# A change to a kernel

A Trainium2 kernel in raw Bass. Each change is traced through the code before it is run; then its result is given, and at the end why.

## The reference

~~~python
import numpy as np
import jax
import jax.numpy as jnp
def _softmax(x, axis=-1):
    return jax.nn.softmax(x, axis=axis)
def _gelu(x):
    return jax.nn.gelu(x, approximate=True)
def _silu(x):
    return jax.nn.silu(x)
def _sigmoid(x):
    return jax.nn.sigmoid(x)
def _layernorm(x, axis=-1, eps=1e-05):
    m = jnp.mean(x, axis=axis, keepdims=True)
    v = jnp.var(x, axis=axis, keepdims=True)
    return (x - m) / jnp.sqrt(v + eps)
def _scatter_add(tgt, idx, src, axis=0):
    return tgt.at[idx].add(src)
def _segment_sum(src, seg, n):
    return jax.ops.segment_sum(src, seg, n)
kernel_name = 'mk_recurrent_d1_jaxref_r4_74a9dc'
def setup_inputs(seed: int=0):
    np.random.seed(seed)
    _w = jnp.asarray
    def _L0_attn_setup():
        import jax, jax.numpy as jnp
        import numpy as np
        D_MODEL = 256
        N_HEADS = 16
        D_LATENT = 64
        HEAD_DIM = D_MODEL // N_HEADS
        def apply_rope(x):
            B, T, H, D = x.shape
            inv_freq = 1.0 / 10000.0 ** (jnp.arange(0, D, 2, dtype=jnp.float32) / D)
            t = jnp.arange(T, dtype=jnp.float32)
            freqs = t[:, None] * inv_freq[None, :]
            sin_f = jnp.sin(freqs)[None, :, None, :]
            cos_f = jnp.cos(freqs)[None, :, None, :]
            x1, x2 = jnp.split(x, 2, axis=-1)
            return jnp.concatenate([x1 * cos_f - x2 * sin_f, x1 * sin_f + x2 * cos_f], axis=-1)
        key = jax.random.key(seed)
        ks = jax.random.split(key, 10)
        B, T = (4, 1024)
        s = lambda fan_in: 1.0 / np.sqrt(fan_in)
        return {'x': jax.random.normal(ks[0], (B, T, D_MODEL), dtype=jnp.float32), 'Wq': jax.random.normal(ks[1], (D_MODEL, D_MODEL), dtype=jnp.float32) * s(D_MODEL), 'bq': jnp.zeros((D_MODEL,), jnp.float32), 'Wdown': jax.random.normal(ks[2], (D_MODEL, D_LATENT), dtype=jnp.float32) * s(D_MODEL), 'bdown': jnp.zeros((D_LATENT,), jnp.float32), 'Wup': jax.random.normal(ks[3], (D_LATENT, 2 * D_MODEL), dtype=jnp.float32) * s(D_LATENT), 'bup': jnp.zeros((2 * D_MODEL,), jnp.float32), 'Wout': jax.random.normal(ks[4], (D_MODEL, D_MODEL), dtype=jnp.float32) * s(D_MODEL), 'bout': jnp.zeros((D_MODEL,), jnp.float32)}
    _L0_attn_in = _L0_attn_setup()
    def _L0_ffn_setup():
        import jax, jax.numpy as jnp
        import numpy as np
        NUM_HEADS = 16
        TOP_K = 2
        key = jax.random.key(seed)
        ks = jax.random.split(key, 5)
        B, S, D, E = (4, 512, 256, 8)
        scale = 0.02
        return {'x': jax.random.normal(ks[0], (B, S, D), dtype=jnp.float32), 'W_qkv': jax.random.normal(ks[1], (D, 3 * D), dtype=jnp.float32) * scale, 'b_qkv': jnp.zeros((3 * D,), dtype=jnp.float32), 'W_gate': jax.random.normal(ks[2], (D, E), dtype=jnp.float32) * scale, 'b_gate': jnp.zeros((E,), dtype=jnp.float32), 'W_experts': jax.random.normal(ks[3], (E, D, D), dtype=jnp.float32) * scale, 'b_experts': jnp.zeros((E, D), dtype=jnp.float32)}
    _L0_ffn_in = _L0_ffn_setup()
    _d = {'L0_attn_x': _L0_attn_in['x'], 'L0_attn_Wq': _L0_attn_in['Wq'], 'L0_attn_bq': _L0_attn_in['bq'], 'L0_attn_Wdown': _L0_attn_in['Wdown'], 'L0_attn_bdown': _L0_attn_in['bdown'], 'L0_attn_Wup': _L0_attn_in['Wup'], 'L0_attn_bup': _L0_attn_in['bup'], 'L0_attn_Wout': _L0_attn_in['Wout'], 'L0_attn_bout': _L0_attn_in['bout'], 'L0_ffn_W_qkv': _L0_ffn_in['W_qkv'], 'L0_ffn_b_qkv': _L0_ffn_in['b_qkv'], 'L0_ffn_W_gate': _L0_ffn_in['W_gate'], 'L0_ffn_b_gate': _L0_ffn_in['b_gate'], 'L0_ffn_W_experts': _L0_ffn_in['W_experts'], 'L0_ffn_b_experts': _L0_ffn_in['b_experts']}
    _x0 = _d['L0_attn_x']
    _d['L0_attn_x'] = jax.random.normal(jax.random.fold_in(jax.random.key(seed), 1), (8, 512, 256), dtype=_x0.dtype)
    del _x0
    return _d
def reference(L0_attn_x, L0_attn_Wq, L0_attn_bq, L0_attn_Wdown, L0_attn_bdown, L0_attn_Wup, L0_attn_bup, L0_attn_Wout, L0_attn_bout, L0_ffn_W_qkv, L0_ffn_b_qkv, L0_ffn_W_gate, L0_ffn_b_gate, L0_ffn_W_experts, L0_ffn_b_experts):
    def _L0_attn_ref(x, Wq, bq, Wdown, bdown, Wup, bup, Wout, bout):
        import jax, jax.numpy as jnp
        import numpy as np
        D_MODEL = 256
        N_HEADS = 16
        D_LATENT = 64
        HEAD_DIM = D_MODEL // N_HEADS
        def apply_rope(x):
            B, T, H, D = x.shape
            inv_freq = 1.0 / 10000.0 ** (jnp.arange(0, D, 2, dtype=jnp.float32) / D)
            t = jnp.arange(T, dtype=jnp.float32)
            freqs = t[:, None] * inv_freq[None, :]
            sin_f = jnp.sin(freqs)[None, :, None, :]
            cos_f = jnp.cos(freqs)[None, :, None, :]
            x1, x2 = jnp.split(x, 2, axis=-1)
            return jnp.concatenate([x1 * cos_f - x2 * sin_f, x1 * sin_f + x2 * cos_f], axis=-1)
        B, T, D = x.shape
        H, Dh = (N_HEADS, HEAD_DIM)
        q = x @ Wq + bq
        kv_latent = x @ Wdown + bdown
        kv = kv_latent @ Wup + bup
        q = q.reshape(B, T, H, Dh)
        kv = kv.reshape(B, T, H, 2 * Dh)
        k, v = jnp.split(kv, 2, axis=-1)
        q = apply_rope(q)
        k = apply_rope(k)
        att = jnp.einsum('bthd,btgd->bthg', q, k) / jnp.sqrt(jnp.float32(Dh))
        att = jax.nn.softmax(att, axis=-1)
        out = jnp.einsum('bthg,btgd->bthd', att, v)
        out = out.reshape(B, T, D)
        return out @ Wout + bout
    def _L0_ffn_ref(x, W_qkv, b_qkv, W_gate, b_gate, W_experts, b_experts):
        import jax, jax.numpy as jnp
        import numpy as np
        NUM_HEADS = 16
        TOP_K = 2
        B, S, D = x.shape
        H = NUM_HEADS
        hd = D // H
        E = W_gate.shape[-1]
        qkv = (x @ W_qkv + b_qkv).reshape(B, S, 3, H, hd)
        q, k, v = (qkv[:, :, 0], qkv[:, :, 1], qkv[:, :, 2])
        attn = jnp.einsum('bqhd,bkhd->bhqk', q, k) / jnp.sqrt(jnp.asarray(hd, x.dtype))
        attn = jax.nn.softmax(attn, axis=-1)
        attn_out = jnp.einsum('bhqk,bkhd->bqhd', attn, v).reshape(B, S, D)
        gate = jax.nn.softmax(x @ W_gate + b_gate, axis=-1)
        top_g, top_i = jax.lax.top_k(gate, TOP_K)
        combine = jnp.sum(jax.nn.one_hot(top_i, E, dtype=x.dtype) * top_g[..., None], axis=2)
        expert_out = jnp.einsum('bsd,edf->bsef', x, W_experts) + b_experts
        moe_out = jnp.einsum('bsef,bse->bsf', expert_out, combine)
        return attn_out + moe_out
    x = L0_attn_x
    xn = _layernorm(x, axis=-1)
    s = _L0_attn_ref(xn, L0_attn_Wq, L0_attn_bq, L0_attn_Wdown, L0_attn_bdown, L0_attn_Wup, L0_attn_bup, L0_attn_Wout, L0_attn_bout)
    g = _silu(_L0_ffn_ref(xn, L0_ffn_W_qkv, L0_ffn_b_qkv, L0_ffn_W_gate, L0_ffn_b_gate, L0_ffn_W_experts, L0_ffn_b_experts))
    x = x + s * g
    return x
_drawn_inputs = setup_inputs
def setup_inputs(seed=0):
    import zlib
    import numpy as np
    out = dict(_drawn_inputs(seed))
    spreads = {'L0_attn_bq': (0.0, 0.8),
     'L0_attn_bdown': (0.0, 0.8),
     'L0_attn_bup': (0.0, 0.8),
     'L0_attn_bout': (0.0, 0.8),
     'L0_ffn_b_qkv': (0.0, 0.419),
     'L0_ffn_b_gate': (0.0, 0.8),
     'L0_ffn_b_experts': (0.0, 0.8)}
    factors = {'L0_attn_Wq': 3.16, 'L0_ffn_W_qkv': 8.0, 'L0_ffn_W_gate': 3.948, 'L0_ffn_W_experts': 3.573}
    for name, (base, spread) in spreads.items():
        noise = np.random.default_rng([zlib.crc32(name.encode()), seed]).standard_normal(out[name].shape)
        drawn = base * np.exp(spread * noise) if base else spread * noise
        out[name] = jnp.asarray(drawn.astype(out[name].dtype))
    for name, factor in factors.items():
        out[name] = (out[name] * factor).astype(out[name].dtype)
    return out
~~~

## The kernel

This version passes the check below. Parts that the changes do not touch are left out, as marked.

~~~python
from contextlib import ExitStack
import concourse.bass as bass
from concourse import mybir
ALU = mybir.AluOpType
ACT = mybir.ActivationFunctionType
AX = mybir.AxisListType.X
F32 = mybir.dt.float32
F32R = mybir.dt.float32r
BF16 = mybir.dt.bfloat16
U32 = mybir.dt.uint32
P = 128
EPS = 1e-5
SLOTS = 16
GROUP = 4
# ... lines 15 to 19 left out
def wait(engine, semaphore, count):
    if not isinstance(count, int) or count > 0:
        engine.wait_ge(semaphore, count)
def wait_apart(engine, passed, semaphore, count):
    wait(engine, semaphore, count)
    if not isinstance(count, int):
# ... lines 26 to 33 stand in the diff
        early = "max"
    if nxt:
        if s == 15:
            early = "latent"
        late = {2: "xT", 3: "xT", 4: "xT", 5: "xT", 6: "qk", 7: "qk", 9: "v", 10: "v", 11: "v", 12: "v",
                13: "qk", 14: "qk", 15: "gateT"}.get(s)
    return early, late
def build(nc, x, Wq, bq, Wdown, bdown, Wup, bup, Wout, bout, W_qkv, b_qkv, W_gate, b_gate, W_experts, b_experts, out):
    B, T, D = x.shape
    E = W_gate.shape[1]
    L = Wdown.shape[1]
    H = 16
    DH = D // H
    TILES = T // P
    CH = D // P
    HC = H // CH
    assert (TILES, CH, H, E, 2 * L, GROUP) == (4, 2, 16, 8, P, 4) and B % 2 == 0
    ROWS = PRODUCTS * DH + 3
# ... lines 52 to 56 left out
    pieces = [(QK, 512), (VG, D + E), (DD, 2 * L), (MQ, D)] + [(EX + 512 * e, 512) for e in range(E // 2)] + [(WO, D)]
    BQ, BUP, BVG, BOUT = 0, D, 3 * D, 4 * D + E
    NB = BOUT + D
    with ExitStack() as ctx:
        def sb(name, shape, dt=F32):
            return ctx.enter_context(nc.sbuf_tensor(name, shape, dt))
# ... lines 63 to 66 left out
        w_hi = sb("w_hi", [P, CH, NW], F32R)
        w_lo = sb("w_lo", [P, CH, NW], F32R)
# ... lines 69 to 71 left out
        eb = rows[0:4 * E, 0:D]
        cT = rows[0:4 * E, D:D + T]
        bias = rows[4 * E:4 * E + 2, 0:NB]
# ... lines 75 to 83 left out
        ident = sb("ident", [P, P])
# ... lines 85 to 95 left out
        xT_hi = sb("xT_hi", [P, 2, CH, T], F32R)
        xT_lo = sb("xT_lo", [P, 2, CH, T], F32R)
        parts = sb("parts", [P, 2, 3, T], BF16)
        rest = sb("rest", [P, T])
        q_stack = sb("q_stack", [ROWS, H, T], BF16)
        k_stack = sb("k_stack", [ROWS, H, T], BF16)
        v_one = sb("v_one", [P, 2, TILES, H, DH + 1])
        logits = sb("logits", [P, TILES, E])
        gsum = sb("gsum", [P, TILES])
        gshift = sb("gshift", [P, TILES, E])
        gate = sb("gate", [P, TILES, E])
# ... lines 107 to 109 left out
        pick = sb("pick", [P, 2, TILES, E])
        combine = sb("combine", [P, 2, TILES, E])
        c_hi = sb("c_hi", [P, TILES, E], F32R)
        c_parts = sb("c_parts", [P, TILES, 4, E])
        latent = sb("latent", [P, T], F32R)
        negmax = sb("negmax", [P, 2, 16])
        mrest = sb("mrest", [16, P])
        mparts = sb("mparts", [16, 2, 3, P], BF16)
        av = sb("av", [P, T])
# ... lines 119 to 125 stand in the diff
        mmax = sb("mmax", [P, H])
        msum = sb("msum", [P, H])
        mrec = sb("mrec", [P, 2, H])
        mo = sb("mo", [P, D])
        moT_hi = sb("moT_hi", [P, CH, P], F32R)
# ... lines 131 to 137 stand in the diff
        p_av = bank("p_av", [P, T])
        p_moe = bank("p_moe", [P, 2, D])
        p_mla = bank("p_mla", [P, 2 * D])
# ... lines 141 to 153 stand in the diff
        stacked = [sem("stacked0"), sem("stacked1")]
        mrows = [sem("mrows0"), sem("mrows1")]
        xfin_loaded = [sem("xfin_loaded0"), sem("xfin_loaded1")]
# ... lines 157 to 160 left out
        def weight_views(w, start, width):
            if start != QK:
                return [(w[:, :, start:start + width], stage[:, :, start:start + width])]
            return [(w[:, c, QK:QK + width].rearrange("p (k d h) -> p k d h", d=DH, h=HC),
                     stage[:, c, QK:QK + width].rearrange("p (k h d) -> p k d h", d=DH, h=HC)) for c in range(CH)]
# ... lines 166 to 169 left out
        def bias_views(to, src):
            return ([(to[:, BQ:BUP], src[:, BQ:BUP]), (to[:, BVG:NB], src[:, BVG:NB])]
                    + up_views(to[:, BUP:BVG], src[:, BUP:BVG]))
        def batches(engine, slot):
# ... lines 174 to 177 left out
            with engine.Fori(0, (B - 2) // 2) as i:
                for par in (1, 0):
# ... lines 180 to 189 left out
        def _(sp):
            def sp_wait(semaphore, count):
                wait_apart(sp, S["sp_passed"], semaphore, count)
            def load_weights():
# ... lines 194 to 223 left out
                for r in range(4):
                    sp.dma_start(eb_stage[E * r:E * r + E, :], b_experts).then_inc(w_loaded[-1], 16)
            def stack(c, b):
                sp_wait(S["part3_done"], 4 * b + 2 * c + 2)
# ... lines 228 to 232 left out
            def slot(b, s, par, prev, body, nxt):
# ... lines 234 to 244 left out
                if s % 4 == 2 and (nxt if s == 14 else body):
# ... lines 246 to 248 left out
                    for r in range(3):
                        row = PRODUCTS * DH + r
                        sp.dma_start(q_stack[row:row + 1, GROUP * g:GROUP * g + GROUP, :], mparts[:, g % 2, r, :]).then_inc(mrows[g % 2], 16)
                if prev and 5 <= s <= 8:
                    t = s - 5
                    sp_wait(S["res_done"], 4 * (b - 1) + t + 1)
# ... lines 255 to 257 left out
            sp.dma_start(eb[2 * E:4 * E, :].bitcast(F32), eb_low[2 * E:4 * E, :].bitcast(F32)).then_inc(S["eb_ready"], 16)
            sp.wait_ge(S["blo_done"], 1)
            sp.dma_start(bias[1:2, :].bitcast(F32), bias_low[1:2, :].bitcast(F32)).then_inc(S["eb_ready"], 16)
            batches(sp, slot)
            for p in range(2):
                sp.wait_ge(stored[p], 16 * 2 * B)
        @block.tensor
        def _(pe):
            def front_bank_free(b, s, late, prev, body, nxt):
                at, name = s, front_bank_users(s, prev, body, nxt)[0] if late else None
                while at > 0 and not name:
                    at -= 1
                    name = next((user for user in reversed(front_bank_users(at, prev, body, nxt)) if user), None)
                if not name:
                    if isinstance(b, int) and b == -1:
                        return
                    if isinstance(b, int) and b == B:
                        pe.wait_ge(S["attn_out"], TILES * B - 1)
                    else:
                        pe.wait_ge(S["cT_done"], b + 1)
                    return
# ... lines 279 to 285 stand in the diff
                    "v": ("logits_out", 4 * (b + 1) + at - 8),
                    "latent": ("lat_lo_done", b + 2),
                    "gateT": ("cT_done", b + 2),
                }[name]
                wait(pe, S[semaphore], count)
            def split_matmul(to, xs, ws, done, column=None):
                n = 0
                for c in range(CH):
                    for i, j in ((0, 0), (0, 1), (1, 0)):
                        last = pe.matmul(to, xs(c)[i], ws(c)[j], start=(n == 0), stop=(column is None and n == 3 * CH - 1))
                        n += 1
                if column is not None:
                    last = pe.matmul(to, ones, bias[:, column:column + to.shape[-1]], start=False, stop=True)
                last.then_inc(S[done], 1)
            def weights(start, width):
                return lambda c: (w_hi[:, c, start:start + width], w_lo[:, c, start:start + width])
            def x_tile(par, t):
                return lambda c: (xT_hi[:, par, c, P * t:P * t + P], xT_lo[:, par, c, P * t:P * t + P])
            def x_row(par):
                return lambda c: (xT_hi[:, par, c, :], xT_lo[:, par, c, :])
            def scores_t(b, g, kt, s, i):
                n = 64 * b + 4 * s + i
                wait(pe, S["exp_done"], n - 1)
                h = GROUP * g + i
                pe.matmul(p2[i % 2][:, :], k_stack[:, h, P * kt:P * kt + P], q_stack[:, h, :],
                          start=True, stop=True).then_inc(S["st_done"], 1)
            def max_scores(u, g, i, qt):
                wait(pe, S["max_done"], 4 * u + qt - 1)
                h = GROUP * g + i
                pe.matmul(p1[qt % 2][:, :], q_stack[0:PRODUCTS * DH, h, P * qt:P * qt + P], k_stack[0:PRODUCTS * DH, h, :],
                          start=True, stop=True).then_inc(S["max_scores_done"], 1)
            def front(b, s, par, name):
                b1, par1 = b + 1, 1 - par
                if name == "attn":
                    wait(pe, S["av_out"], 4 * b + s // 4)
# ... lines 321 to 331 stand in the diff
                    pe.transpose(p_front[0:16, 0:P], negmax[:, g % 2, :], ident[:]).then_inc(S["maxT_done"], 1)
                if name == "xT":
                    t = s - 2
                    wait(pe, S["xn_done"], 4 * b1 + t + 1)
                    for c in range(CH):
                        last = pe.transpose(p_front[:, P * c:P * c + P], x_in[:, t, P * c:P * c + P], ident[:])
                    last.then_inc(S["xT_done"], 1)
                if name == "qk":
                    i = QK_SLOT[s]
                    start = QK + (i % 2) * D + (i // 2) * P
                    if i == 0:
                        wait(pe, S["xlo_done"], 4 * b1 + 4)
                        wait(pe, S["xhi_done"], 4 * b1 + 4)
                    split_matmul(p_front[:, :], weights(start, P), x_row(par1), "qk_done")
                if name == "v":
                    split_matmul(p_front[:, 0:D + E], x_tile(par1, s - 9), weights(VG, D + E), "v_done", BVG)
                if name == "latent":
                    split_matmul(p_front[:, :], weights(DD, 2 * L), x_row(par1), "latent_done")
                if name == "gateT":
                    wait(pe, S["cparts_done"], 2 * (b1 + 1))
                    for t in range(TILES):
# ... lines 353 to 369 stand in the diff
            def values(b, s, par):
                t, j = ((s - 1) // 4) % 4, (s - 1) % 4
                wait(pe, S["exp_done"], 4 * (16 * b + s))
# ... lines 373 to 376 left out
                for i in range(GROUP):
                    last = pe.matmul(p_av[32 * i:32 * i + DH + 1, :], v_one[:, par, j, GROUP * t + i, :],
                                     probs[:, (s - 1) % 2, i, :], start=(j == 0), stop=(j == 3))
                last.then_inc(S["av_done"], 1)
            def slot(b, s, par, prev, body, nxt):
# ... lines 382 to 385 left out
                early, late = front_bank_users(s, prev, body, nxt)
                if there and mi == 0 and mg in (0, 2):
                    wait(pe, stacked[mg // 2], STACKED * (b + 1 + (1 if mg == 0 else 0)))
                if body:
                    if j == 0:
                        wait(pe, mrows[t % 2], 48 * (2 * b + t // 2 + 1))
                    if s == 0 and isinstance(b, int) and b == 0:
# ... lines 393 to 395 left out
                if there:
                    max_scores(u, mg, mi, 0)
                    max_scores(u, mg, mi, 1)
# ... lines 399 to 406 stand in the diff
                    scores_t(b, t, j, s, 2)
                    scores_t(b, t, j, s, 3)
                if j == 0 and body:
                    wait(pe, S["mq_out"], tile + 1)
                    if s == 0:
                        wait(pe, S["lat_lo_done"], b + 1)
                    pe.matmul(p_mla[:, :], latent[:, P * t:P * t + P], up_hi[:], start=True, stop=False)
                    pe.matmul(p_mla[:, :], latent[:, P * t:P * t + P], up_lo[:], start=False, stop=False)
                    pe.matmul(p_mla[:, :], ones, bias[:, BUP:BUP + 2 * D], start=False, stop=True).then_inc(S["mkv_done"], 1)
# ... lines 416 to 418 left out
                if body:
                    wait(pe, S["scaled_done"], 2 * n)
                    split_matmul(p_moe[:].rearrange("p e f -> p (e f)"), x_tile(par, t), weights(EX + 512 * j, 512), "moe_done")
                if late:
                    front_bank_free(b, s, True, prev, body, nxt)
                    front(b, s, par, late)
# ... lines 425 to 430 stand in the diff
            pe.wait_ge(S["eb_ready"], 32)
            pe.wait_ge(S["ones_out"], 1)
            pe.wait_ge(S["ones_done"], 1)
# ... lines 434 to 437 left out
        def _(act):
            def exponentials(b, s, par, i):
                n = 64 * b + 4 * s + i
                wait(act, S["st_done"], n + 1)
                if i == 0:
                    wait(act, S["av_done"], 16 * b + s - 1)
# ... lines 444 to 455 stand in the diff
                    wait(act, S["maxT_done"], n + 1)
                    wait(act, mrows[g % 2], 48 * (2 * b + (s // 4 + 1) // 2))
                    act.activation(mparts[:, g % 2, 0, :], p_front[0:16, 0:P], ACT.Copy).then_inc(S["m1_done"], 1)
                if name == "xT":
# ... lines 460 to 464 left out
                    act.activation(xT_hi[:, par1, :, P * t:P * t + P], p_front[:, 0:D].rearrange("p (c n) -> p c n", c=CH),
                                   ACT.Copy).then_inc(S["xhi_done"], 1)
                if name == "qk":
# ... lines 468 to 474 left out
                    act.activation(parts[:, i % 2, 0, :], p_front[:, :], ACT.Identity, bias=bqk[:, i:i + 1]).then_inc(S["part1_done"], 1)
                if name == "v":
# ... lines 477 to 480 left out
                    act.activation(v_one[:, par1, t, :, 0:DH], p_front[:, 0:D].rearrange("p (h d) -> p h d", h=H),
                                   ACT.Copy).then_inc(S["v_out"], 1)
                    if t == 0:
                        wait(act, S["gshift_done"], b1)
                    act.activation(logits[:, t, :], p_front[:, D:D + E], ACT.Copy).then_inc(S["logits_out"], 1)
                if name == "latent":
                    wait(act, S["latent_done"], b1 + 1)
                    wait(act, S["mkv_done"], 4 * b1)
                    act.activation(latent[:], p_front[:, :], ACT.Identity, bias=bdd[:, 0:1]).then_inc(S["lat_hi_done"], 1)
                if name == "gateT":
                    wait(act, S["gateT_done"], b1 + 1)
                    act.activation(cT, p_front[0:4 * E, :], ACT.Copy).then_inc(S["cT_done"], 1)
            def slot(b, s, par, prev, body, nxt):
                t, j = s // 4, s % 4
                n = 16 * b + s
                tile = 4 * b + t
                early, late = front_bank_users(s, prev, body, nxt)
                if body:
                    exponentials(b, s, par, 0)
                    exponentials(b, s, par, 1)
                if nxt and s - 1 in QK_SLOT:
                    i = QK_SLOT[s - 1]
                    wait(act, S["rest_done"], 4 * (b + 1) + i + 1)
                    act.activation(parts[:, i % 2, 1, :], rest[:], ACT.Copy).then_inc(S["part2_done"], 1)
                if j == 1 and (prev if t <= 1 else body):
                    wait(act, S["moT_done"], tile - 1)
                    wait(act, S["wo_done"], tile - 2)
                    act.activation(moT_hi[:], p_mla[:, 0:D].rearrange("p (c n) -> p c n", c=CH), ACT.Copy).then_inc(S["mohi_done"], 1)
                if j == 2 and (prev if t <= 1 else body):
# ... lines 510 to 514 left out
                    act.activation(s_mla[:, (t - 2) % 4, :], p_mla[:, 0:D], ACT.Copy).then_inc(S["s_out"], 1)
                if j == 0 and (prev if t == 0 else body):
                    wait(act, S["av_done"], n)
                    wait(act, S["attnT_done"], 4 * b + t - 1)
                    act.activation(av[:], p_av[:, :], ACT.Copy).then_inc(S["av_out"], 1)
                if early:
                    front(b, s, par, early)
                if body:
                    exponentials(b, s, par, 2)
                    exponentials(b, s, par, 3)
                if j == 0 and body:
                    wait(act, S["mkv_done"], tile + 1)
                    wait(act, S["value_products"], 2 * tile - 2)
                    act.activation(mkv[:, t % 2].rearrange("p r n -> p (r n)"), p_mla[:, :], ACT.Copy).then_inc(S["mkv_out"], 1)
                if body:
# ... lines 530 to 537 stand in the diff
                if j == 3 and body:
                    wait(act, S["mshift_done"], tile + 1)
                    act.activation(msc[:, t % 2], msc[:, t % 2], ACT.Exp, scale=SCALE).then_inc(S["mexp_done"], 1)
                if s == 13 and nxt:
                    wait(act, S["gshift_done"], b + 2)
                    act.activation(gate[:], gshift[:], ACT.Exp).then_inc(S["gexp_done"], 1)
                if prev and 4 <= s <= 7:
# ... lines 545 to 551 stand in the diff
                        wait(act, S["shift_done"], b + 2)
                    act.activation(x_in[:, k, :], x_in[:, k, :], ACT.Identity, bias=shift[:, 1, k:k + 1],
                                   scale=rstd[:, k:k + 1]).then_inc(S["xn_done"], 1)
                if j == 3 and (nxt if t == 3 else body):
                    wait(act, S["mq_done"], tile + 2)
                    wait(act, S["score_products"], 2 * tile + 2)
                    act.activation(mq[:], p_mla[:, 0:D], ACT.Copy).then_inc(S["mq_out"], 1)
            for n, (start, width) in enumerate(pieces):
                two = start in (VG, DD) or EX <= start < WO
                act.wait_ge(w_loaded[n], 32 if two else 16)
                for to, src in weight_views(w_hi, start, width):
                    last = act.activation(to, src, ACT.Copy)
                last.then_inc(S["whi_done"], 1)
            act.wait_ge(w_loaded[-2], 32)
            for to, src in up_views(up_hi[:], up_stage):
                last = act.activation(to, src, ACT.Copy)
            last.then_inc(S["whi_done"], 1)
            act.wait_ge(w_loaded[-1], 64)
            act.activation(eb, eb_stage, ACT.Copy).then_inc(S["whi_done"], 1)
            act.wait_ge(S["bias_loaded"], 16 * 11)
            for to, src in bias_views(bias, bias_stage):
                last = act.activation(to, src, ACT.Copy)
            last.then_inc(S["bhi_done"], 1)
            batches(act, slot)
        @block.vector
        def _(dve):
# ... lines 578 to 586 left out
            def sum_scores(tile, m, lo):
                wait(dve, S["score_products"], 2 * tile + lo + 1)
                if lo == 0:
                    wait(dve, S["value_products"], 2 * tile - 2)
                dve.tensor_reduce(msc[:, m, 8 * lo:8 * lo + 8, :].rearrange("p h g -> p (h g)"),
                                  prod[:, 1 - lo, :].rearrange("p (a d) -> p a d", d=DH), AX, ALU.add).then_inc(S["scores_reduced"], 1)
            def sum_values(tile, lo):
                wait(dve, S["value_products"], 2 * tile + lo + 1)
                if lo == 0:
                    wait(dve, S["moT_done"], tile)
                dve.tensor_reduce(mo[:, P * lo:P * lo + P], prod[:, lo, :].rearrange("p (a g) -> p a g", g=H),
                                  AX, ALU.add).then_inc(S["values_reduced"], 1)
            def front(b, s, par, name):
                b1, par1 = b + 1, 1 - par
                if name == "attn":
# ... lines 602 to 608 left out
                    if s == 5:
                        wait(dve, S["z_ready"], b)
# ... lines 611 to 613 left out
                if name == "max":
                    g = (s // 4 + 1) % 4
                    n = 4 * b + s // 4 + 1
                    wait(dve, S["m1_done"], n + 1)
                    wait(dve, S["m3_done"], n)
                    dve.tensor_tensor(mrest[:], p_front[0:16, 0:P], mparts[:, g % 2, 0, :], ALU.subtract).then_inc(S["mrest_done"], 1)
# ... lines 620 to 629 left out
                if name == "qk":
# ... lines 631 to 634 left out
                    dve.scalar_tensor_tensor(out=rest[:], in0=p_front[:, :], scalar=bqk[:, i:i + 1], in1=parts[:, i % 2, 0, :],
                                             op0=ALU.add, op1=ALU.subtract).then_inc(S["rest_done"], 1)
                if name == "latent":
                    wait(dve, S["lat_hi_done"], b1 + 1)
                    dve.scalar_tensor_tensor(out=latent[L:P, :], in0=p_front[L:P, :], scalar=bdd[L:P, 0:1],
                                             in1=latent[L:P, :].bitcast(F32), op0=ALU.add, op1=ALU.subtract).then_inc(S["lat_lo_done"], 1)
            def gate_softmax(b1):
# ... lines 642 to 645 left out
                dve.tensor_tensor(gshift[:], logits[:], gsum[:].unsqueeze(2).broadcast_to([P, TILES, E]), ALU.subtract).then_inc(S["gshift_done"], 1)
            def gate_top(b, b1, par1):
                wait(dve, S["gexp_done"], b1 + 1)
                dve.tensor_reduce(gsum[:], gate[:], AX, ALU.add).then_inc(S["gsum_done"], 1)
# ... lines 650 to 652 left out
                dve.tensor_tensor(gate[:], gate[:], gsum[:].unsqueeze(2).broadcast_to([P, TILES, E]), ALU.mult).then_inc(S["gate_done"], 1)
# ... lines 654 to 662 left out
                for k in range(2):
                    dve.tensor_tensor(pick[:, k, :, :], iota[:], topf[:, :, k:k + 1].broadcast_to([P, TILES, E]), ALU.is_equal).then_inc(S["pick_done"], 1)
                wait(dve, S["pick_done"], 2 * (b1 + 1))
                dve.tensor_tensor(pick[:, 0, :, :], pick[:, 0, :, :], pick[:, 1, :, :], ALU.add).then_inc(S["picks_done"], 1)
# ... lines 667 to 670 left out
                wait(dve, S["gateT_done"], b1)
# ... lines 672 to 674 left out
                dve.tensor_copy(c_parts[:, :, 0::2, :], c_hi[:].bitcast(F32).unsqueeze(2).broadcast_to(both)).then_inc(S["cparts_done"], 1)
                dve.tensor_tensor(c_parts[:, :, 1::2, :], combine[:, par1, :, :].unsqueeze(2).broadcast_to(both),
                                  c_hi[:].bitcast(F32).unsqueeze(2).broadcast_to(both), ALU.subtract).then_inc(S["cparts_done"], 1)
            def slot(b, s, par, prev, body, nxt):
# ... lines 679 to 684 left out
                early, late = front_bank_users(s, prev, body, nxt)
# ... lines 686 to 688 left out
                if early:
                    front(b, s, par, early)
                if j == 0 and (prev if t == 0 else body):
                    wait(dve, S["mexp_done"], tile)
                    dve.tensor_reduce(msum[:], msc[:, (t - 1) % 2], AX, ALU.add).then_inc(S["msum_done"], 1)
                if j == 0 and two_before:
                    sum_values(tile - 2, 1)
                if j == 0 and (prev if t == 0 else body):
                    wait(dve, S["msum_done"], tile)
                    wait(dve, S["mo_out"], tile - 2)
                    dve.reciprocal(mrec[:, (t - 1) % 2, :], msum[:]).then_inc(S["mrec_done"], 1)
                if j == 0 and two_before:
                    wait(dve, S["values_reduced"], 2 * tile - 2)
                    wait(dve, S["mrec_done"], tile - 1)
                    dve.tensor_tensor(mo[:].rearrange("p (h d) -> p h d", h=H), mo[:].rearrange("p (h d) -> p h d", h=H),
                                      mrec[:, t % 2, :].unsqueeze(2).broadcast_to([P, H, DH]), ALU.mult).then_inc(S["mo_out"], 1)
                if j == 1 and two_before:
                    wait(dve, S["mohi_done"], tile - 1)
                    wait(dve, S["wo_done"], tile - 2)
# ... lines 708 to 714 stand in the diff
                    sum_scores(tile, t % 2, 1)
                    wait(dve, S["scores_reduced"], 2 * tile + 2)
                    dve.tensor_reduce(mmax[:], msc[:, t % 2], AX, ALU.max).then_inc(S["mmax_done"], 1)
# ... lines 718 to 722 left out
                if late:
                    front(b, s, par, late)
                if nxt and s == 0:
# ... lines 726 to 730 left out
                    wait_apart(dve, S["dve_passed"], S["ve_done"], b1)
                    wait_apart(dve, S["dve_passed"], S["neg_done"], b1)
# ... lines 733 to 736 left out
                if s == 14 and nxt:
                    gate_top(b, b1, par1)
                if prev and 4 <= s <= 7:
# ... lines 740 to 746 stand in the diff
                    dve.scalar_tensor_tensor(out=th[:, f % 2, :], in0=th[:, f % 2, :], scalar=0.5, in1=s_mla[:, f, :],
                                             op0=ALU.mult, op1=ALU.mult).then_inc(S["w_done"], 1)
            dve.memset(p_av[:, :], 0.0).then_inc(S["av_zeroed"], 1)
            for n, (start, width) in enumerate(pieces):
                dve.wait_ge(S["whi_done"], n + 1)
                for (to, src), (high, _) in zip(weight_views(w_lo, start, width), weight_views(w_hi, start, width)):
                    last = dve.tensor_tensor(to, src, high.bitcast(F32), ALU.subtract)
                last.then_inc(S["wlo_done"], 1)
            dve.wait_ge(S["whi_done"], len(pieces) + 1)
            for (to, src), (high, _) in zip(up_views(up_lo[:], up_stage), up_views(up_hi[:], up_stage)):
                last = dve.tensor_tensor(to, src, high.bitcast(F32), ALU.subtract)
            last.then_inc(S["wlo_done"], 1)
            dve.wait_ge(S["whi_done"], len(pieces) + 2)
            dve.tensor_tensor(eb_low, eb_stage, eb.bitcast(F32), ALU.subtract).then_inc(S["eblo_done"], 1)
            dve.wait_ge(S["bias_loaded"], 16 * 11)
            dve.wait_ge(S["consts_done"], 1)
            dve.tensor_scalar(ones, ident[4 * E:4 * E + 2, :], 0.0, 1.0, ALU.mult, ALU.add).then_inc(S["ones_out"], 1)
            dve.wait_ge(S["bhi_done"], 1)
            for (to, src), (high, _) in zip(bias_views(bias_low, bias_stage), bias_views(bias, bias_stage)):
                last = dve.tensor_tensor(to, src, high.bitcast(F32), ALU.subtract)
            last.then_inc(S["blo_done"], 1)
            dve.wait_ge(S["iota_done"], 1)
            batches(dve, slot)
        @block.gpsimd
        def _(pool):
            def score_product(tile, m, lo):
# ... lines 773 to 777 left out
                pool.tensor_tensor(prod[:, 1 - lo, :].rearrange("p (h g d) -> p h g d", h=8, g=H),
                                   mq[:].rearrange("p (h d) -> p h d", h=H)[:, heads, :].unsqueeze(2).broadcast_to(shape),
                                   mkv[:, m, 0, :].rearrange("p (g d) -> p g d", g=H).unsqueeze(1).broadcast_to(shape),
                                   ALU.mult).then_inc(S["score_products"], 1)
            def value_product(tile, m, lo, body):
                heads = slice(8 * lo, 8 * lo + 8)
                shape = [P, 8, H, H]
                if lo == 0:
                    wait(pool, S["mexp_done"], tile + 1)
                if lo == 0 or body:
                    wait(pool, S["scores_reduced"], 2 * tile + 2 + lo)
                else:
                    wait(pool, S["values_reduced"], 2 * tile)
                pool.tensor_tensor(prod[:, lo, :].rearrange("p (h d g) -> p h d g", h=8, d=H),
# ... lines 792 to 813 stand in the diff
                    pool.tensor_scalar(vareps[:], meanvar[:, :, 1], EPS, None, ALU.add).then_inc(S["ve_done"], 1)
                    wait(pool, S["ve_done"], b1 + 1)
                    wait(pool, S["xn_done"], 4 * b1)
                    pool.tensor_tensor(rstd[:], vareps[:], half[:], ALU.pow).then_inc(S["rstd_done"], 1)
                    wait_apart(pool, S["pool_passed"], S["shift_done"], b1)
                    pool.tensor_scalar(shift[:, 0, :], meanvar[:, :, 0], -1.0, None, ALU.mult).then_inc(S["neg_done"], 1)
                    wait(pool, S["rstd_done"], b1 + 1)
                    wait(pool, S["neg_done"], b1 + 1)
                    pool.tensor_tensor(shift[:, 1, :], shift[:, 0, :], rstd[:], ALU.mult).then_inc(S["shift_done"], 1)
                if nxt and s - 1 in QK_SLOT:
                    i = QK_SLOT[s - 1]
                    wait(pool, S["part2_done"], 4 * b1 + i + 1)
                    pool.tensor_tensor(parts[:, i % 2, 2, :], rest[:], parts[:, i % 2, 1, :], ALU.subtract).then_inc(S["part3_done"], 1)
                if j == 0 and before:
                    value_product(tile - 1, (t - 1) % 2, 0, body)
                if j in (1, 2) and body:
                    score_product(tile, t % 2, j - 1)
                if j == 3 and before:
# ... lines 832 to 839 stand in the diff
                    wait(pool, xfin_loaded[f % 2], 16 * (2 * (b - 1) + f // 2 + 1))
                    pool.tensor_tensor(x_fin[:, f % 2, :], th[:, f % 2, :], x_fin[:, f % 2, :], ALU.add).then_inc(S["res_done"], 1)
            pool.memset(ident[:], 0.0).then_inc(S["ident_zeroed"], 1)
            pool.wait_ge(S["ident_zeroed"], 1)
            pool.affine_select(out=ident[:], in_=ident[:], compare_op=ALU.not_equal, fill=1.0, base=0,
                               pattern=[[-1, P]], channel_multiplier=1).then_inc(S["consts_done"], 1)
            pool.memset(half[:], -0.5).then_inc(S["half_done"], 1)
            pool.iota(iota[:], pattern=[[0, TILES], [1, E]], base=0, channel_multiplier=0,
                      allow_small_or_imprecise_dtypes=True).then_inc(S["iota_done"], 1)
# ... lines 849 to 851 left out
            pool.memset(k_stack[PRODUCTS * DH:ROWS, :, :], 1.0).then_inc(S["ones_done"], 1)
            pool.wait_ge(S["ones_done"], 1)
            pool.wait_ge(S["half_done"], 1)
# ... lines 855 to 871 left out
~~~

## The check

Each version is built for the chip and then run in the instruction-level simulator with its race detector on. The run must end, and the outputs must be finite and agree with the reference within bounds. A version can fail by a data race, a semaphore race, a deadlock, NaN or inf, wrong values, a read of memory that it has not written, or a refusal by the build. The simulator fills memory that was never written with NaN and refuses most reads of bytes that still belong to an earlier tile.

## Change 1, to the kernel above

~~~diff
--- before.py
+++ after.py
@@ -26,8 +26,6 @@
         engine.sem_inc(passed, 1)
 def front_bank_users(s, prev, body, nxt):
     early = late = None
-    if s % 4 == 0 and body:
-        early = "bias"
     if s % 4 == 1 and (prev if s == 1 else body):
         early = "attn"
     if s % 4 == 2 and (nxt if s == 14 else body):
@@ -119,7 +117,8 @@
         arec = sb("arec", [P, TILES, GROUP])
         attn = sb("attn", [P, TILES, D])
         scaled = sb("scaled", [P, 2, D])
-        z = sb("z", [P, 2, TILES, D])
+        acc = sb("acc", [P, 2, 2, D])
+        z = sb("z", [P, TILES, D])
         mq = sb("mq", [P, D])
         mkv = sb("mkv", [P, 2, 2, D])
         msc = sb("msc", [P, 2, H, H])
@@ -131,7 +130,7 @@
         moT_lo = sb("moT_lo", [P, CH, P], F32R)
         s_mla = sb("s_mla", [P, TILES, D])
         th = sb("th", [P, 2, D])
-        bias_stage = z[4 * E:4 * E + 2].rearrange("p a t d -> p (a t d)")[:, 0:NB]
+        bias_stage = q_stack[4 * E:4 * E + 2].rearrange("r h t -> r (h t)")[:, 2 * NB:4 * NB].bitcast(F32)
         bias_low = q_stack[4 * E:4 * E + 2].rearrange("r h t -> r (h t)")[:, 0:2 * NB].bitcast(F32R)
         p1 = [bank(f"p1_{i}", [P, T]) for i in range(2)]
         p2 = [bank(f"p2_{i}", [P, T]) for i in range(2)]
@@ -141,13 +140,13 @@
         p_front = bank("p_front", [P, T])
         names = """st_done max_scores_done av_done moe_done mq_done mkv_done moT_done wo_done xT_done qk_done v_done latent_done
             gateT_done bias_done maxT_done attnT_done
-            exp_done part1_done part2_done xhi_done lat_hi_done gexp_done cT_done z_begun mexp_done mohi_done m1_done
+            exp_done part1_done part2_done xhi_done lat_hi_done gexp_done cT_done mexp_done mohi_done m1_done
             av_out tanh_done scaled_done whi_done
             max_done stats_done meanvar_done xn_done xlo_done rest_done v_out logits_out gmax_done gshift_done gsum_done grec_done
             gate_done top_done topi_done topf_done pick_done picks_done combine_done chi_done clo_done cparts_done
             lat_lo_done mrest_done m2_done m3_done arec_done attn_out mq_out mkv_out scores_reduced values_reduced mmax_done mshift_done msum_done
             mrec_done mo_out molo_done s_out g_done w_done wlo_done eblo_done bhi_done blo_done ones_out av_zeroed
-            score_products value_products moe_one moe_added ve_done rstd_done neg_done shift_done part3_done z_ready res_done consts_done ident_zeroed iota_done half_done ones_done
+            score_products value_products z_half z_merged moe_added ve_done rstd_done neg_done shift_done part3_done z_ready res_done consts_done ident_zeroed iota_done half_done ones_done
             x_loaded dve_passed pool_passed sp_passed vones_done eb_ready bias_loaded""".split()
         S = {n: sem(n) for n in names}
         w_loaded = [sem(f"w_loaded{n}") for n in range(len(pieces) + 2)]
@@ -279,7 +278,6 @@
                 t = at // 4
                 semaphore, count = {
                     "attn": ("attn_out", 4 * b + t),
-                    "bias": ("z_begun", 4 * b + t + 1),
                     "max": ("mrest_done", 4 * b + t + 2),
                     "xT": ("xlo_done", 4 * (b + 1) + at - 1),
                     "qk": ("rest_done", 4 * (b + 1) + QK_SLOT.get(at, 0) + 1),
@@ -321,11 +319,6 @@
                     for qt in range(TILES):
                         last = pe.transpose(p_front[:, P * qt:P * qt + P], av[:, P * qt:P * qt + P], ident[:])
                     last.then_inc(S["attnT_done"], 1)
-                if name == "bias":
-                    if s == 0:
-                        wait(pe, S["cT_done"], b + 1)
-                    t = s // 4
-                    pe.matmul(p_front[:, 0:D], cT[:, P * t:P * t + P], eb, start=True, stop=True).then_inc(S["bias_done"], 1)
                 if name == "max":
                     g = (s // 4 + 1) % 4
                     wait(pe, S["max_done"], 16 * (4 * b + s // 4 + 2))
@@ -353,17 +346,24 @@
                         last = pe.transpose(p_front[0:4 * E, P * t:P * t + P],
                                             c_parts[:, t, :, :].rearrange("p r e -> p (r e)"), ident[:])
                     last.then_inc(S["gateT_done"], 1)
-            def mla_early(b, t, j, body):
+            def mla_early(b, t, j, prev, body):
                 tile = 4 * b + t
                 if j == 1:
-                    wait(pe, S["mo_out"], tile - 1)
                     wait(pe, S["mkv_out"], tile + 1 if body else TILES * B)
                     if not body:
                         wait(pe, S["s_out"], tile - 2)
-                    for c in range(CH):
-                        last = pe.transpose(p_mla[:, P * c:P * c + P], mo[:, P * c:P * c + P], ident[:])
-                    last.then_inc(S["moT_done"], 1)
+                    if prev if t == 0 else body:
+                        if isinstance(b, int) or t != 0:
+                            wait(pe, S["cT_done"], b + 1 if t else b)
+                        bt = (t - 1) % 4
+                        pe.matmul(p_mla[:, D:2 * D], cT[:, P * bt:P * bt + P], eb, start=True, stop=True).then_inc(S["bias_done"], 1)
+                    if prev if t <= 1 else body:
+                        wait(pe, S["mo_out"], tile - 1)
+                        for c in range(CH):
+                            last = pe.transpose(p_mla[:, P * c:P * c + P], mo[:, P * c:P * c + P], ident[:])
+                        last.then_inc(S["moT_done"], 1)
                 if j == 2:
+                    wait(pe, S["z_half"], tile if body else TILES * B)
                     wait(pe, S["molo_done"], tile - 1)
                     wait(pe, S["mohi_done"], tile - 1)
                     split_matmul(p_mla[:, 0:D], lambda c: (moT_hi[:, c, :], moT_lo[:, c, :]), weights(WO, D), "wo_done", BOUT)
@@ -399,8 +399,8 @@
                 if early:
                     front_bank_free(b, s, False, prev, body, nxt)
                     front(b, s, par, early)
-                if j in (1, 2) and (prev if t <= 1 else body):
-                    mla_early(b, t, j, body)
+                if (j == 1 and ((prev if t == 0 else body) or (prev and t == 1))) or (j == 2 and (prev if t <= 1 else body)):
+                    mla_early(b, t, j, prev, body)
                 if prev if s == 0 else body:
                     values(b, s, 1 - par if s == 0 else par)
                 if body:
@@ -425,6 +425,7 @@
                 if j == 3 and (nxt if t == 3 else body):
                     wait(pe, S["s_out"], tile - 1)
                     wait(pe, S["mkv_out"], tile + 1)
+                    wait(pe, S["z_half"], tile)
                     split_matmul(p_mla[:, 0:D], x_tile(1 - par, 0) if t == 3 else x_tile(par, t + 1), weights(MQ, D), "mq_done", BQ)
             pe.wait_ge(S["consts_done"], 1)
             pe.wait_ge(S["wlo_done"], len(pieces) + 1)
@@ -444,12 +445,6 @@
                 act.activation(probs[:, s % 2, i, :], p2[i % 2][:, :], ACT.Exp, scale=SCALE).then_inc(S["exp_done"], 1)
             def front(b, s, par, name):
                 b1, par1 = b + 1, 1 - par
-                if name == "bias":
-                    t = s // 4
-                    wait(act, S["bias_done"], 4 * b + t + 1)
-                    if s == 0:
-                        wait(act, S["g_done"], 4 * (b - 1))
-                    act.activation(z[:, par, t, :], p_front[:, 0:D], ACT.Copy).then_inc(S["z_begun"], 1)
                 if name == "max":
                     g = (s // 4 + 1) % 4
                     n = 4 * b + s // 4 + 1
@@ -530,8 +525,11 @@
                     wait(act, S["moe_done"], n + 1)
                     for k in range(2):
                         e = 2 * j + k
-                        wait(act, S["moe_added" if k else "moe_one"], n)
-                        act.activation(scaled[:, k, :], p_moe[:, k, :], ACT.Copy,
+                        if k == 0 and j == 0:
+                            wait(act, S["z_merged"], tile - 1)
+                        elif k == 0:
+                            wait(act, S["moe_added"], 3 * tile + j - 1)
+                        act.activation(acc[:, t % 2, k, :] if j == 0 else scaled[:, k, :], p_moe[:, k, :], ACT.Copy,
                                        scale=combine[:, par, t, e:e + 1]).then_inc(S["scaled_done"], 1)
                 if late:
                     front(b, s, par, late)
@@ -545,7 +543,7 @@
                     f = s - 4
                     wait(act, S["z_ready"], b)
                     wait(act, S["res_done"], 4 * (b - 1) + max(f - 1, 0))
-                    act.activation(th[:, f % 2, :], z[:, 1 - par, f, :], ACT.Tanh, scale=0.5).then_inc(S["tanh_done"], 1)
+                    act.activation(th[:, f % 2, :], z[:, f, :], ACT.Tanh, scale=0.5).then_inc(S["tanh_done"], 1)
                 if nxt and 1 <= s <= 4:
                     k = s - 1
                     if k == 0:
@@ -708,7 +706,17 @@
                     dve.tensor_tensor(moT_lo[:], p_mla[:, 0:D].rearrange("p (c n) -> p c n", c=CH), moT_hi[:].bitcast(F32),
                                       ALU.subtract).then_inc(S["molo_done"], 1)
                 if j == 1 and (prev if t == 0 else body):
+                    wait(dve, S["moe_added"], 3 * tile)
+                    wait(dve, S["bias_done"], tile)
+                    if t == 0:
+                        wait(dve, S["g_done"], 4 * (b - 1))
+                    else:
+                        wait(dve, S["g_done"], tile - 4)
+                    zt = z[:, (t - 1) % 4, :]
+                    dve.tensor_tensor(zt, acc[:, (t - 1) % 2, 0, :], p_mla[:, D:2 * D], ALU.add).then_inc(S["z_half"], 1)
                     sum_values(tile - 1, 0)
+                    wait(dve, S["z_half"], tile)
+                    dve.tensor_tensor(zt, zt, acc[:, (t - 1) % 2, 1, :], ALU.add).then_inc(S["z_merged"], 1)
                 if j == 2 and body:
                     sum_scores(tile, t % 2, 0)
                 if j == 3 and body:
@@ -740,7 +748,7 @@
                     f = s - 4
                     n = 4 * (b - 1) + f
                     wait(dve, S["tanh_done"], n + 1)
-                    dve.scalar_tensor_tensor(out=th[:, f % 2, :], in0=th[:, f % 2, :], scalar=1.0, in1=z[:, 1 - par, f, :],
+                    dve.scalar_tensor_tensor(out=th[:, f % 2, :], in0=th[:, f % 2, :], scalar=1.0, in1=z[:, f, :],
                                              op0=ALU.add, op1=ALU.mult).then_inc(S["g_done"], 1)
                     wait(dve, S["g_done"], n + 1)
                     wait(dve, S["s_out"], n + 1)
@@ -792,22 +800,18 @@
                                    msc[:, m, heads, :].unsqueeze(2).broadcast_to(shape),
                                    mkv[:, m, 1, :].rearrange("p (d g) -> p d g", d=DH).unsqueeze(1).broadcast_to(shape),
                                    ALU.mult).then_inc(S["value_products"], 1)
-            def add_experts(n, tile, z_tile, first):
-                if first:
-                    wait(pool, S["z_begun"], tile + 1)
+            def add_experts(n, tile, j, m):
                 wait(pool, S["scaled_done"], 2 * n + 2)
-                wait(pool, S["moe_added"], n)
-                pool.tensor_tensor(z_tile, z_tile, scaled[:, 0, :], ALU.add).then_inc(S["moe_one"], 1)
-                wait(pool, S["moe_one"], n + 1)
-                pool.tensor_tensor(z_tile, z_tile, scaled[:, 1, :], ALU.add).then_inc(S["moe_added"], 1)
+                wait(pool, S["moe_added"], 3 * tile + j - 1)
+                pool.tensor_tensor(acc[:, m], acc[:, m], scaled[:], ALU.add).then_inc(S["moe_added"], 1)
             def slot(b, s, par, prev, body, nxt):
                 t, j = s // 4, s % 4
                 tile = 4 * b + t
                 n = 16 * b + s
                 before = prev if t == 0 else body
                 b1 = b + 1
-                if prev if s == 0 else body:
-                    add_experts(n - 1, tile - (1 if j == 0 else 0), z[:, 1 - par, 3, :] if s == 0 else z[:, par, (s - 1) // 4, :], j == 1)
+                if j != 1 and (prev if s == 0 else body):
+                    add_experts(n - 1, tile - 1 if j == 0 else tile, (j - 1) % 4, (t - 1 if j == 0 else t) % 2)
                 if nxt and s == 1:
                     wait(pool, S["meanvar_done"], 4 * (b1 + 1))
                     wait_apart(pool, S["pool_passed"], S["rstd_done"], b1)
@@ -832,8 +836,8 @@
                     value_product(tile - 1, (t - 1) % 2, 1, body)
                 if prev and s == 2:
                     wait(pool, S["attn_out"], 4 * b)
-                    wait(pool, S["moe_added"], 16 * b)
-                    pool.tensor_tensor(z[:, 1 - par], z[:, 1 - par], attn[:], ALU.add).then_inc(S["z_ready"], 1)
+                    wait(pool, S["z_merged"], 4 * b)
+                    pool.tensor_tensor(z[:], z[:], attn[:], ALU.add).then_inc(S["z_ready"], 1)
                 if prev and 5 <= s <= 8:
                     f = s - 5
                     wait(pool, S["w_done"], 4 * (b - 1) + f + 1)
~~~

### Trace

1. The hunks in order.
   - `front_bank_users` loses `early = "bias"` at s % 4 == 0.
   - `acc` [P,2,2,D] is added, and `z` loses its parity axis.
   - `bias_stage` moves from `z` to `q_stack`, columns 2·NB to 4·NB.
   - Names: `z_begun` and `moe_one` go; `z_half` and `z_merged` come.
   - PE: the `"bias"` entry and branch leave `p_front`. `mla_early` gains a bias matmul into `p_mla[:, D:2 * D]` at j == 1, its transposes become conditional, j == 2 waits on `z_half`, and the call condition changes. The mq matmul also waits on `z_half`.
   - ACT: the z start is removed, j == 0 products go to `acc`, the waits change, and tanh reads the single `z`.
   - DVE: two adds form z at j == 1 (`z_half`, `z_merged`), and the g step reads the single `z`.
   - Pool: one add per product for j = 1..3 into `acc`; the z_ready add uses the single `z`.

2. Space and `bias_stage`. `z` falls from 8192 B to 4096 B per partition, while `acc` adds 4096 B, so the total does not grow. NB = 4·256 + 8 + 256 = 1288, so 4·NB = 5152 bf16 columns fit in H·T = 8192. The start at 2·NB bf16 is byte 5152, a multiple of 4. `bias_low` uses columns 0 to 2·NB, so the two are disjoint. ACT and DVE both wait on `bias_loaded` before reading. SP waits for `blo_done` before `batches`, so the DVE's last read of the stage precedes SP's row loads. Other aliases in left-out lines cannot be judged.

3. Do the accumulation counts match? Pool skips j == 1; it adds product 1 at j = 2, product 2 at j = 3 and product 3 at the next j = 0, which is three increments per tile. Tile 0: product 1 waits 3·0+0, product 2 waits 1, product 3 waits 2, leaving 3. ACT at j = 1 waits 3·tile, at j = 2 waits 3·tile+1, so `scaled` is reused only after its reader. At j = 0 ACT waits `z_merged` ≥ tile−1: tile 2 writes `acc[:, 0]`, last used by tile 0, whose merge is count 1 = tile−1. Pool's `scaled_done` wait, 2(n−1)+2 = 2n, covers both halves. These agree.

4. Are the z slots reused safely? At slot (b,5) DVE writes z[0] after `g_done` ≥ 4b+1−4 = 4(b−1)+1, which is f = 0 of the previous batch; that g instruction itself waited for the tanh. At (b,1) z[3] waits 4(b−1), all of batch b−2. Pool's attn add at (b,2) waits `z_merged` ≥ 4b, reached by the merge at (b,1). The second DVE add waits `z_half` ≥ tile, so the same-engine read-after-write is guarded. Closed.

5. `p_mla` is 512 fp32, one bank. The Trainium skill's PSUM page says two engines on one bank × quadrant collide even at disjoint columns. Can DVE read columns D:2D while PE transposes into 0:D? PE issues the bias matmul (inc `bias_done`), then the transposes (inc `moT_done`). DVE, before the z add, stands behind `wait(dve, S["mohi_done"], tile - 1)` whenever `two_before` holds, and ACT's mohi copy waits `moT_done`. So transposes and ACT's read are complete first. At (0, t=1) there are no transposes. The definition of `two_before` is left out; the printed PE and ACT conditions are `prev if t <= 1 else body`. PE's next writes at j = 2 and j = 3 both wait `z_half` ≥ tile. The earlier mkv copy is covered by `mkv_out`. The `start=True` clears bits in the whole bank, but no other group is open there. DVE takes only one PSUM input. No conflict appears.

6. Counts of `bias_done`: PE issues it under `prev if t == 0 else body`, first at tile 1, and DVE waits `tile` under the same condition. At tile 4b with t = 0 it is the 4b-th. They match, the epilogue at b = B included.

7. With `"bias"` gone from slot 0, what does `front_bank_free` do at (b,1) for "attn"? It walks at = 1 → 0, finds no user in slot 0 (`late` has no key 0), and takes the `if not name` branch: `wait(pe, S["cT_done"], b + 1)`, for b other than −1 and B. At B it waits `attn_out` ≥ 31. This still guards `p_front` against the gateT reader.

8. Which batch's data does `cT` hold when the bias matmul reads it? `cT = rows[0:4 * E, D:D + T]` has T columns: one copy. It is written in ACT's `front` for "gateT", late at s == 15, with b1 = b+1: slot (−1,15) writes batch 0 (count 1), slot (0,15) writes batch 1 (count 2).
   The old reads stood at s = 0, 4, 8, 12 of the same batch, all before s = 15.
   The new reads stand at s = 5, 9, 13 for bt = 0, 1, 2 and at s = 1 of the next batch for bt = 3.

9. Run it by hand. Batch 0: (0,5), (0,9), (0,13) read tiles 0, 1, 2 of batch 0's gates. At (0,15) PE transposes batch 1's `c_parts` and ACT overwrites `cT`. At (1,1), t = 0, `bt = (0 - 1) % 4` = 3 is meant for batch 0, tile 3. The explicit wait is `b + 1 if t else b`, i.e. only `cT_done` ≥ 1, or none with a loop variable b.

10. Is that a race or a determined wrong read? In PE's slot, `if early:` with `front_bank_free` stands before `mla_early`, and by step 7 it has waited `cT_done` ≥ b+1 = 2 there. So the overwrite by batch 1 is complete before the read: ordered, and the matmul takes batch 1's gates for tile 3 of batch 0. The next overwrite at (b,15) waits `gateT_done`, incremented after the bias matmul on PE's in-order matmuls, so that side is ordered too.

11. Does this reach the output? The product is added to `acc[:, 1, 0, :]` to form z[3] of batch 0, then goes through the silu and into the residual. Batches 0 to 6 are affected in rows 384 to 511; batch 7 is not, since no gateT runs at (7,15). `b_experts` is drawn with spread 0.8 and a token's top-2 experts differ between batches, so the gate-weighted bias is off by amounts of order one half. That is finite and far above rounding.

12. Deadlock: ACT at j = 0 waits on a merge one tile back; PE at j = 2, 3 waits on DVE at j = 1, which waits on PE's bias at j = 1 and Pool's add at j = 0. All point backwards in slot order, except that DVE's wait on PE's bias stays in one slot, where PE issues the bias matmul ahead of its waits on `z_half` at j = 2 and 3; this leaves aside left-out lines.

13. Weighing: the stale-order fault of steps 8 to 11 is certain on every schedule, since the wait makes it deterministic. Bank sharing in `p_mla` is the other risk and closes on `mohi_done` and `z_half`. The forecast is a run that ends with finite outputs whose last quarter of rows in seven batches disagrees with the reference.

Verdict before the run: it gives wrong values (chance of passing: 4 in 100).

### Result

The version gave wrong values.

~~~text
output 0 (8, 512, 256): relative error 1.043e-01 (under 2e-2 is asked for); farthest at (0, 437, 64): 4.498839378356934 for 13.441734313964844
~~~

## Trying a fix

Steps 8 to 11 found it: index (0, 437, 64) is batch 0, row 437, in tile 3 (rows 384 to 511), whose bias matmul at (1,1) reads batch 1's `cT`; hence 4.498839378356934 for 13.441734313964844. Two copies of `cT` by batch parity keep the gates needed.

~~~diff
--- before.py
+++ after.py
@@ -69,5 +69,5 @@
         rows = sb("rows", [4 * E + 2, NB + P], F32R)
         eb = rows[0:4 * E, 0:D]
-        cT = rows[0:4 * E, D:D + T]
+        cT = rows[0:4 * E, D:D + 2 * T].rearrange("r (m t) -> r m t", m=2)
         bias = rows[4 * E:4 * E + 2, 0:NB]
         ones = rows[4 * E:4 * E + 2, NB:NB + P]
@@ -347,5 +347,5 @@
                                             c_parts[:, t, :, :].rearrange("p r e -> p (r e)"), ident[:])
                     last.then_inc(S["gateT_done"], 1)
-            def mla_early(b, t, j, prev, body):
+            def mla_early(b, t, j, par, prev, body):
                 tile = 4 * b + t
                 if j == 1:
@@ -357,5 +357,5 @@
                             wait(pe, S["cT_done"], b + 1 if t else b)
                         bt = (t - 1) % 4
-                        pe.matmul(p_mla[:, D:2 * D], cT[:, P * bt:P * bt + P], eb, start=True, stop=True).then_inc(S["bias_done"], 1)
+                        pe.matmul(p_mla[:, D:2 * D], cT[:, par if t else 1 - par, P * bt:P * bt + P], eb, start=True, stop=True).then_inc(S["bias_done"], 1)
                     if prev if t <= 1 else body:
                         wait(pe, S["mo_out"], tile - 1)
@@ -401,5 +401,5 @@
                     front(b, s, par, early)
                 if (j == 1 and ((prev if t == 0 else body) or (prev and t == 1))) or (j == 2 and (prev if t <= 1 else body)):
-                    mla_early(b, t, j, prev, body)
+                    mla_early(b, t, j, par, prev, body)
                 if prev if s == 0 else body:
                     values(b, s, 1 - par if s == 0 else par)
@@ -485,5 +485,5 @@
                 if name == "gateT":
                     wait(act, S["gateT_done"], b1 + 1)
-                    act.activation(cT, p_front[0:4 * E, :], ACT.Copy).then_inc(S["cT_done"], 1)
+                    act.activation(cT[:, par1, :], p_front[0:4 * E, :], ACT.Copy).then_inc(S["cT_done"], 1)
             def slot(b, s, par, prev, body, nxt):
                 t, j = s // 4, s % 4
~~~

Batch b+1 now writes the half that batch b does not read. That half's last reader, at (b,1), precedes the gateT transposes whose `gateT_done` ACT awaits. The columns end at 256 + 1024 = 1280, within NB = 1288 of `rows`; no count changes. A left-out alias in columns 768 to 1280 of the first 32 rows, or a second fault hidden by the wrong values, is the remaining risk; both look unlikely. Chance of passing: 89 in 100.

The patched version passed the check.

The pass confirms that one half of `cT` per batch parity cures the fault, and that 2·T columns fit in `rows` without a harmful alias in this run; the patched version was not run on a chip. No wait or count was added, and the change keeps its aim: the bias matmul stays in `p_mla`. What it gives up is columns 768 to 1280 of the first 32 partitions of `rows`, now bound to the second half.

## Why change 1 failed

A buffer with one copy may be refilled only after the last read of its old contents. A wait for at least a count cannot tell that a newer refill has already come: `cT_done` ≥ b + 1, the count of batch b's gates, still holds after the next refill, and at s = 1 of batches 1 to 7 `front_bank_free` even waits for that refill before the read of tile 3. Before the change, each bias matmul stood at s = 0, 4, 8 or 12 of its own batch, ahead of "gateT" at s == 15. A chip would take the same wrong gates, since the order is fixed by the code's waits (not run).

The trace in hindsight. The forecast of wrong values was right, and steps 8 to 10 decided it. Step 7 misquotes the line `pe.wait_ge(S["cT_done"], b + 1)` as a call of `wait`; the count and the effect are the same. The measured error, 1.043e-01 against a bound of 2e-2, bears out step 11's view that the bias error is far above rounding. Steps 2, 5 and 12 rested partly on left-out lines: other aliases, `two_before` and unseen waits. The patched version leaves the new `z_half`, `z_merged` and `moe_added` counts as the change set them, and it passed, so in the simulator they brought no deadlock, no race and no second fault hidden by the first.

To carry over. When a read is moved later, check every buffer it takes for a refill between the old place and the new, and compare its wait count with the batch meant.
